# Moving the product bound of the open attention units, with its semaphore bookkeeping, from the vector engine to the GpSimd engine

A Trainium2 kernel in raw Bass, reviewed for correctness before it was run.

## The reference

~~~python
import numpy as np
import jax
import jax.numpy as jnp
def _softmax(x, axis=-1):
    return jax.nn.softmax(x, axis=axis)
def _gelu(x):
    return jax.nn.gelu(x, approximate=True)
def _silu(x):
    return jax.nn.silu(x)
def _sigmoid(x):
    return jax.nn.sigmoid(x)
def _layernorm(x, axis=-1, eps=1e-05):
    m = jnp.mean(x, axis=axis, keepdims=True)
    v = jnp.var(x, axis=axis, keepdims=True)
    return (x - m) / jnp.sqrt(v + eps)
def _scatter_add(tgt, idx, src, axis=0):
    return tgt.at[idx].add(src)
def _segment_sum(src, seg, n):
    return jax.ops.segment_sum(src, seg, n)
kernel_name = 'mk_seq_preln_d1_jaxref_r4_5a07e1'
def setup_inputs(seed: int=0):
    np.random.seed(seed)
    _w = jnp.asarray
    def _L0_attn_setup():
        import jax, jax.numpy as jnp
        import numpy as np
        EPS = 1e-05
        def exp_map_at_origin(v, c):
            sqrt_c = jnp.sqrt(c)
            v_norm = jnp.maximum(jnp.linalg.norm(v, axis=-1, keepdims=True), EPS)
            return 1.0 / sqrt_c * jnp.tanh(sqrt_c * v_norm) * (v / v_norm)
        def log_map_at_origin(y, c):
            sqrt_c = jnp.sqrt(c)
            y_norm = jnp.maximum(jnp.linalg.norm(y, axis=-1, keepdims=True), EPS)
            y_norm_clamped = jnp.minimum(y_norm, 1.0 / sqrt_c - EPS)
            return 1.0 / sqrt_c * jnp.arctanh(sqrt_c * y_norm_clamped) * (y / y_norm)
        def poincare_distance(x, y, c):
            sqrt_c = jnp.sqrt(c)
            xns = jnp.sum(x * x, axis=-1, keepdims=True)
            yns = jnp.sum(y * y, axis=-1, keepdims=True)
            xy = jnp.einsum('bhsd,bhtd->bhst', x, y)
            xnsb = xns
            ynsb = jnp.swapaxes(yns, -2, -1)
            diff_norm_sq = xnsb - 2.0 * xy + ynsb
            denom = jnp.maximum((1.0 - c * xnsb) * (1.0 - c * ynsb), EPS)
            arg = jnp.maximum(1.0 + 2.0 * c * diff_norm_sq / denom, 1.0 + EPS)
            return 1.0 / sqrt_c * jnp.arccosh(arg)
        key = jax.random.key(seed)
        ks = jax.random.split(key, 5)
        B, S, D = (2, 256, 256)
        x = jax.random.normal(ks[0], (B, S, D), dtype=jnp.float32)
        scale = 0.02
        W_q = scale * jax.random.normal(ks[1], (D, D), dtype=jnp.float32)
        W_k = scale * jax.random.normal(ks[2], (D, D), dtype=jnp.float32)
        W_v = scale * jax.random.normal(ks[3], (D, D), dtype=jnp.float32)
        W_o = scale * jax.random.normal(ks[4], (D, D), dtype=jnp.float32)
        return {'x': x, 'W_q': W_q, 'W_k': W_k, 'W_v': W_v, 'W_o': W_o, 'log_c': jnp.zeros((), jnp.float32), 'beta': jnp.zeros((), jnp.float32), 'attention_bias': jnp.zeros((), jnp.float32)}
    _L0_attn_in = _L0_attn_setup()
    def _L0_ffn_setup():
        import jax, jax.numpy as jnp
        import numpy as np
        FEATURES = 256
        D_IN = 256
        def fp8_gemm_optimized(x, input_scale, kernel, kernel_scale):
            s_in = input_scale[0]
            s_k = kernel_scale[0]
            x_q = (x.astype(jnp.float32) / s_in).astype(jnp.float8_e4m3fn)
            k_q = (kernel.astype(jnp.float32) / s_k).astype(jnp.float8_e4m3fn)
            y = jnp.dot(x_q.astype(jnp.float32), k_q.astype(jnp.float32), preferred_element_type=jnp.float32)
            return y * (s_in * s_k)
        key = jax.random.key(seed)
        kx, kk, kb = jax.random.split(key, 3)
        x = jax.random.normal(kx, (4, 2048, D_IN), dtype=jnp.float32)
        limit = np.sqrt(6.0 / (D_IN + FEATURES)).astype(np.float32)
        kernel = jax.random.uniform(kk, (D_IN, FEATURES), dtype=jnp.float32, minval=-limit, maxval=limit).astype(jnp.bfloat16)
        input_scale = jnp.ones((1,), dtype=jnp.float32)
        kernel_scale = jnp.ones((1,), dtype=jnp.float32)
        bias = jnp.zeros((FEATURES,), dtype=jnp.bfloat16)
        return {'x': x, 'kernel': kernel, 'input_scale': input_scale, 'kernel_scale': kernel_scale, 'bias': bias}
    _L0_ffn_in = _L0_ffn_setup()
    _d = {'L0_attn_x': _L0_attn_in['x'], 'L0_attn_W_q': _L0_attn_in['W_q'], 'L0_attn_W_k': _L0_attn_in['W_k'], 'L0_attn_W_v': _L0_attn_in['W_v'], 'L0_attn_W_o': _L0_attn_in['W_o'], 'L0_attn_log_c': _L0_attn_in['log_c'], 'L0_attn_beta': _L0_attn_in['beta'], 'L0_attn_attention_bias': _L0_attn_in['attention_bias'], 'L0_ffn_kernel': _L0_ffn_in['kernel'], 'L0_ffn_input_scale': _L0_ffn_in['input_scale'], 'L0_ffn_kernel_scale': _L0_ffn_in['kernel_scale'], 'L0_ffn_bias': _L0_ffn_in['bias']}
    _x0 = _d['L0_attn_x']
    _d['L0_attn_x'] = jax.random.normal(jax.random.fold_in(jax.random.key(seed), 1), (8, 1024, 256), dtype=_x0.dtype)
    del _x0
    return _d
def reference(L0_attn_x, L0_attn_W_q, L0_attn_W_k, L0_attn_W_v, L0_attn_W_o, L0_attn_log_c, L0_attn_beta, L0_attn_attention_bias, L0_ffn_kernel, L0_ffn_input_scale, L0_ffn_kernel_scale, L0_ffn_bias):
    def _L0_attn_ref(x, W_q, W_k, W_v, W_o, log_c, beta, attention_bias):
        import jax, jax.numpy as jnp
        import numpy as np
        EPS = 1e-05
        def exp_map_at_origin(v, c):
            sqrt_c = jnp.sqrt(c)
            v_norm = jnp.maximum(jnp.linalg.norm(v, axis=-1, keepdims=True), EPS)
            return 1.0 / sqrt_c * jnp.tanh(sqrt_c * v_norm) * (v / v_norm)
        def log_map_at_origin(y, c):
            sqrt_c = jnp.sqrt(c)
            y_norm = jnp.maximum(jnp.linalg.norm(y, axis=-1, keepdims=True), EPS)
            y_norm_clamped = jnp.minimum(y_norm, 1.0 / sqrt_c - EPS)
            return 1.0 / sqrt_c * jnp.arctanh(sqrt_c * y_norm_clamped) * (y / y_norm)
        def poincare_distance(x, y, c):
            sqrt_c = jnp.sqrt(c)
            xns = jnp.sum(x * x, axis=-1, keepdims=True)
            yns = jnp.sum(y * y, axis=-1, keepdims=True)
            xy = jnp.einsum('bhsd,bhtd->bhst', x, y)
            xnsb = xns
            ynsb = jnp.swapaxes(yns, -2, -1)
            diff_norm_sq = xnsb - 2.0 * xy + ynsb
            denom = jnp.maximum((1.0 - c * xnsb) * (1.0 - c * ynsb), EPS)
            arg = jnp.maximum(1.0 + 2.0 * c * diff_norm_sq / denom, 1.0 + EPS)
            return 1.0 / sqrt_c * jnp.arccosh(arg)
        B, S, D = x.shape
        H = 16
        dh = D // H
        c = jax.nn.softplus(log_c)
        beta_pos = jax.nn.softplus(beta)
        def split_heads(t):
            return jnp.transpose(t.reshape(B, S, H, dh), (0, 2, 1, 3))
        q_t = split_heads(x @ W_q.T)
        k_t = split_heads(x @ W_k.T)
        v_t = split_heads(x @ W_v.T)
        q_h = exp_map_at_origin(q_t, c)
        k_h = exp_map_at_origin(k_t, c)
        v_h = exp_map_at_origin(v_t, c)
        dist = poincare_distance(q_h, k_h, c)
        scores = -beta_pos * dist - attention_bias
        weights = jax.nn.softmax(scores, axis=-1)
        v_tan = log_map_at_origin(v_h, c)
        out_tan = jnp.einsum('bhst,bhtd->bhsd', weights, v_tan)
        out_hyp = exp_map_at_origin(out_tan, c)
        out_heads_tan = log_map_at_origin(out_hyp, c)
        concat = jnp.transpose(out_heads_tan, (0, 2, 1, 3)).reshape(B, S, D)
        return concat @ W_o.T
    def _L0_ffn_ref(x, kernel, input_scale, kernel_scale, bias):
        import jax, jax.numpy as jnp
        import numpy as np
        FEATURES = 256
        D_IN = 256
        def fp8_gemm_optimized(x, input_scale, kernel, kernel_scale):
            s_in = input_scale[0]
            s_k = kernel_scale[0]
            x_q = (x.astype(jnp.float32) / s_in).astype(jnp.float8_e4m3fn)
            k_q = (kernel.astype(jnp.float32) / s_k).astype(jnp.float8_e4m3fn)
            y = jnp.dot(x_q.astype(jnp.float32), k_q.astype(jnp.float32), preferred_element_type=jnp.float32)
            return y * (s_in * s_k)
        dtype = jnp.bfloat16
        x = x.astype(dtype)
        orig_shape = x.shape
        x2 = x.reshape(-1, x.shape[-1])
        y = fp8_gemm_optimized(x2, input_scale, kernel, kernel_scale)
        y = y.astype(dtype) + bias
        return y.reshape(orig_shape[:-1] + (FEATURES,))
    x = L0_attn_x
    x = x + _L0_attn_ref(_layernorm(x, axis=-1), L0_attn_W_q, L0_attn_W_k, L0_attn_W_v, L0_attn_W_o, L0_attn_log_c, L0_attn_beta, L0_attn_attention_bias)
    x = x + _L0_ffn_ref(_layernorm(x, axis=-1), L0_ffn_kernel, L0_ffn_input_scale, L0_ffn_kernel_scale, L0_ffn_bias)
    return x
_drawn_inputs = setup_inputs
def setup_inputs(seed=0):
    import zlib
    import numpy as np
    out = dict(_drawn_inputs(seed))
    spreads = {'L0_ffn_bias': (0.0, 0.1)}
    factors = {'L0_attn_W_q': 8.0, 'L0_attn_W_k': 8.0, 'L0_attn_W_v': 6.168, 'L0_attn_W_o': 6.331}
    for name, (base, spread) in spreads.items():
        noise = np.random.default_rng([zlib.crc32(name.encode()), seed]).standard_normal(out[name].shape)
        drawn = base * np.exp(spread * noise) if base else spread * noise
        out[name] = jnp.asarray(drawn.astype(out[name].dtype))
    for name, factor in factors.items():
        out[name] = (out[name] * factor).astype(out[name].dtype)
    return out
~~~

## The kernel before

This version passed the check below.

Parts that the change does not touch are left out, as marked.

~~~python
import math
from contextlib import ExitStack
import concourse.bass as bass
from concourse import mybir
ALU = mybir.AluOpType
ACT = mybir.ActivationFunctionType
AX = mybir.AxisListType
F32 = mybir.dt.float32
BF16 = mybir.dt.bfloat16
I32 = mybir.dt.int32
P = 128
ACT_SET = "natural_log_exp_and_others"
EPS = 1e-5
U_EXACT = 500.0
A_FLOOR = 1e-8
THETA_MAX = 14.4
EXPONENT_MAX = 60.0
B, S, D = 8, 1024, 256
H, DH = 16, 16
HG, HPG = 4, 4
GT = 4
GTOK = GT * P
NG = B * S // GTOK
KT = S // P
RD = 18
RU = 19
HB = 32
NS = 16
VW = DH + NS
PW = 2 * DH + NS
STEPS = HG * KT
N = NG * STEPS
UNIT = 4
RING = 4
FLT_MAX = 3.4028234e38
BOTH = 2
EARLY = 4
PROJECT_SLOTS = 37
FINISH_SLOTS = 35
PROJECT_USES = {("X", 0): (4, BOTH), ("X", 1): (5, BOTH),
# ... lines 41 to 45 left out
TOLD = 12
FINISH_USES = {("T", 0): (13, BOTH), ("T", 1): (14, BOTH), ("W", 0): (15, BOTH), ("W", 1): (16, BOTH),
               ("W", 2): (17, BOTH), ("W", 3): (19, BOTH),
               ("Q", 0): (30, BOTH), ("Y", 0): (31, 0), ("Y", 1): (31, 1)}
BARE = (6,)
SHORT_SLOTS = {20: (20, 21, 22), 21: (23, 24), 22: (25,), 23: (26, 27), 24: (28, 29), 25: (30,), 26: (), 27: (31, 32), 28: (33,),
               29: (34,), 30: (), 31: ()}
SUM_STEPS = 10
FIRST_USES = {("A", 0): (2, 0), ("R", 4): (2, 0), ("A", 1): (2, 0), ("R", 5): (3, BOTH), ("R", 6): (6, BOTH),
              ("R", 7): (14, BOTH), ("R", 0): (17, BOTH), ("R", 1): (19, BOTH), ("R", 2): (20, BOTH),
              ("R", 3): (21, BOTH)}
SECOND_USES = dict(PROJECT_USES)
# ... lines 58 to 60 left out
FIRST_FILLS = ([("X", 0, 0, 6), ("X", 0, 1, 7)] + [("M", 0, i, (2, 3, 4, 5, 6, 7, 2, 3)[i]) for i in range(8)]
# ... lines 62 to 64 left out
FIRST_PLACE = {(kind, n, i): j for j, (kind, n, i, bank) in enumerate(FIRST_FILLS)}
# ... lines 66 to 79 left out
def quantise_e4m3fn(v, steps, values, spare, spare2, out):
# ... lines 81 to 83 left out
    steps(v.tensor_tensor(out, spare2, spare, ALU.subtract))
def hold(eng, passed):
    eng.sem_inc(passed, 1)
def _sb(nc, ctx, name, shape, dt=F32):
    return ctx.enter_context(nc.sbuf_tensor(name, shape, dt))
def _sem(nc, ctx, name):
    return ctx.enter_context(nc.semaphore(name))
def setup_stage(nc, ctx, g, scratch, kraw, kval, ktmp, ktmp2):
# ... lines 92 to 107 left out
    def sync_kernel(sp):
        sp.dma_start(kraw, g.ffn_w.rearrange("(c p) d -> p c d", p=P)).then_inc(k_in, 16)
    def pool_first(pool):
        step = Steps(pool, g_steps, 0)
        step.mark(pool.memset(g.ident[:, :], 0.0))
        step.mark(pool.memset(g.ident_b[:, :], 0.0))
        step.mark(pool.memset(g.sel[:, :], 0.0))
        pool.memset(ones_r, 1.0).then_inc(consts, 1)
        pool.memset(ones_rb, 1.0).then_inc(consts, 1)
        step.settle()
        for m in (g.ident, g.ident_b):
# ... lines 119 to 153 left out
    def vector(v):
# ... lines 155 to 158 left out
        step(v.tensor_scalar(t[:, 20:22], t[:, 0:2], -1.0, None, ALU.mult))
        v.tensor_tensor(t[:, 6:8], t[:, 0:2], t[:, 20:22], ALU.min).then_inc(to_act, 1)
        step(v.tensor_scalar(t[:, 22:24], t[:, 0:2], 0.0, None, ALU.max))
        v.wait_ge(to_dve, 2)
# ... lines 163 to 201 left out
SEED = 1597463007.0
# ... lines 203 to 225 left out
def project_stage(nc, ctx, g, a, uses):
# ... lines 227 to 255 left out
    OWN = {0: 9, 1: 10, 9: 2, 12: 2, 15: 2, 17: 3, 18: 7, 19: 3, 21: 2, 22: 4, 23: 5, 24: 4}
    PER = sum(OWN.values())
    def pool_zero(pool, setup):
        step = Steps(pool, zeroed, 0)
        pool.wait_ge(xn_rdy, 1)
        step(pool.memset(rows[:, :, :, :, DH:], 0.0))
        step(pool.memset(a.vals[:, :, :, :, DH:VW], 0.0))
        step(pool.memset(rows[:, 0, :, :, 16:17], 1.0))
        step(pool.memset(rows[:, 1, :, :, 17:18], -1.0))
        setup.await_eab(pool)
        for kt in range(KT):
            for half in range(2):
# ... lines 268 to 270 left out
    ZEROED = 4 + NS
    def sync(sp, n, k):
# ... lines 273 to 275 left out
        if k == 36:
# ... lines 277 to 288 left out
            sp.wait_ge(rows_rdy, 2 * n + 2)
            sp.dma_start(g.rk_d[b, :, :, kts], a.rk[:, b % 2, :, kts]).then_inc(a.stored, 16)
    def first_sync(sp, which):
        if which == 0:
# ... lines 293 to 373 left out
    def copy(v, n, key):
# ... lines 375 to 388 left out
        elif kind == "R":
            qk, hg = i // HG, i % HG
            if i == 0 and n >= 3:
                v.wait_ge(a.pv_done, STEPS * (n - 2))
                v.wait_ge(a.stored, 64 * n)
            if qk == 0:
# ... lines 395 to 402 left out
        else:
# ... lines 404 to 406 left out
            if n:
                v.sem_inc(a.b7_copied, 1)
            for j, (uq, uk) in enumerate(pairs):
                step.mark(v.tensor_tensor(prod[:, j, :], amx[:, uq, 0:H], amx[:, uk, H:], ALU.mult))
# ... lines 411 to 415 left out
            for j, (uq, uk) in enumerate(pairs):
                o = ((2 * b + uq) * 2 + uk) * HG
                step.mark(v.tensor_scalar(a.opens[:, o:o + HG], prod[:, j, 0:HG], EPS, None, ALU.is_gt))
            step.settle()
            assert step.n == (4 if u == 0 else 10)
            v.sem_inc(a.open_rdy, 1)
    def scalar(act, n, k):
        if k == 21:
            act.wait_ge(n_rdy, n + 1)
            act.activation(e[:, :, :], nrm[:, :, :], ACT.Exp, scale=g.M2SC).then_inc(e_rdy, 1)
    def first_vector(v, n, step):
# ... lines 427 to 430 left out
        v.wait_ge(reduced, GT * n + GT)
        step(v.tensor_scalar(ss[:, :, :], ss[:, :, :], EPS * EPS, None, ALU.max))
        for k in (18, 19, 35):
            if k == 35 and n == 0:
# ... lines 435 to 448 left out
    def vector(v, n, k, first=None):
# ... lines 450 to 453 left out
        if k == 0:
# ... lines 455 to 463 left out
            step.settle()
            step(v.tensor_scalar(veps[:, :], mv[:, :, 1], EPS, None, ALU.add))
        if k == 1:
            root_guess(v, step, veps[:, :], rstd[:, :])
# ... lines 468 to 473 left out
        if k in (9, 12, 15, 17):
# ... lines 475 to 479 left out
            if t == GT - 1:
                step(v.tensor_scalar(ss[:, :, :], ss[:, :, :], EPS * EPS, None, ALU.max))
        if k == 18:
            root_guess(v, step, ss[:, :, :], y[:, :, :])
# ... lines 484 to 487 left out
        if k == (31 if n == 2 else 35):
            step = first or Steps(v, g_steps, 2 * (n - 2))
            step(v.tensor_scalar(vg[:, :, :], y[:, :, 2 * H:], g.ZS, 1.0, ALU.mult, ALU.min))
            step(v.tensor_scalar(vg[:, :, :], vg[:, :, :], g.EAB, None, ALU.mult))
            if b >= 2:
                v.wait_ge(a.pv_done, 2 * STEPS * (b - 1))
                v.wait_ge(a.stored, 64 * n)
            for odd in range(2):
# ... lines 496 to 514 left out
        if k == 24:
# ... lines 516 to 518 left out
            step.mark(v.tensor_copy(rows[:, 0, :, :, 18], rp[:, :, 0:H]))
            step.mark(v.tensor_copy(a.rk[:, b % 2, :, u * GT:(u + 1) * GT], rp[:, :, H:].rearrange("p t h -> p h t")))
            step.mark(v.tensor_scalar(rows[:, 1, :, :, 16], tt[:, :, H:], -1.0, None, ALU.mult))
            if n >= 2:
# ... lines 523 to 533 left out
def finish_stage(nc, ctx, g, prefix, on, b7_filled, b7_copied, uses):
# ... lines 535 to 546 left out
    vf, sp1, sp2 = xt[:, :, :].rearrange("p t d -> p (t d)"), sq[:, :, :, :].rearrange("p t h d -> p (t h d)"), \
        ocT[:, :, :].rearrange("p c n -> p (c n)")
    (f_in, oc_rdy, xq_rdy, yb_rdy, res_rdy, res_out, steps_v) = (_sem(nc, ctx, prefix + n) for n in (
        "in", "oc", "xq", "yb", "res", "out", "steps_v"))
    psb = g.ps[:, 7, :].bitcast(BF16)
    OWN = {3: 1, 4: 2, 6: 11, 15: 1, 16: 1, 17: 1, 19: 1, 21: 5, 22: 10, 23: 4, 24: 2, 25: 2, 27: 2, 33: 1}
    PER = sum(OWN.values())
# ... lines 554 to 610 left out
    def vector(v, n, k, on_rdy=None):
# ... lines 612 to 616 left out
        if k == 4:
            step(v.tensor_reduce(ss[:, :, :], sq[:, :, :, :], AX.X, ALU.add))
            step(v.tensor_scalar(ss[:, :, :], ss[:, :, :], EPS * EPS, None, ALU.max))
        if k == 6:
            root_guess(v, step, ss[:, :, :], y[:, :, :])
            newton(v, step, ss[:, :, :], y[:, :, :], y2[:, :, :], 3)
            step(v.tensor_scalar(y[:, :, :], y[:, :, :], g.ZS, 1.0, ALU.mult, ALU.min))
        if k == 7:
            v.tensor_tensor(scaled[:, :, :, :].rearrange("p t h d -> p (t h) d"),
# ... lines 626 to 632 left out
        if k == 21:
# ... lines 634 to 636 left out
            step.settle()
            step(v.tensor_scalar(veps[:, :], mv[:, :, 1], EPS, None, ALU.add))
        if k == 22:
            root_guess(v, step, veps[:, :], rstd[:, :])
# ... lines 641 to 666 left out
    (l_steps, l_scaled, l_filled, l_act, l_vec) = (
        _sem(nc, ctx, prefix + "last_" + n) for n in ("steps", "scaled", "filled", "act", "vec"))
    LAST_OWN = {27: 1, 28: 2, 29: 7, 30: 4}
    LAST = NG - 1
# ... lines 671 to 676 left out
    def last_heads(v, step, hs, pieces):
# ... lines 678 to 680 left out
        if 28 in pieces:
            step(v.tensor_reduce(ss[:, :, hs], sq[:, :, hs, :], AX.X, ALU.add))
            step(v.tensor_scalar(ss[:, :, hs], ss[:, :, hs], EPS * EPS, None, ALU.max))
        if 29 in pieces:
            root_guess(v, step, ss[:, :, hs], y[:, :, hs])
            newton(v, step, ss[:, :, hs], y[:, :, hs], y2[:, :, hs], 2)
        if 30 in pieces:
            newton(v, step, ss[:, :, hs], y[:, :, hs], y2[:, :, hs], 1)
            step(v.tensor_scalar(y[:, :, hs], y[:, :, hs], g.ZS, 1.0, ALU.mult, ALU.min))
        if 31 in pieces:
            v.tensor_tensor(scaled[:, :, hs, :], on[:, :, hs, :],
# ... lines 692 to 746 left out
    def last_vector(v, largest_weight, general_flag):
# ... lines 748 to 761 left out
        step.settle()
        step(v.tensor_scalar(veps[:, :], mv[:, :, 1], EPS, None, ALU.add))
        root_guess(v, step, veps[:, :], rstd[:, :])
        newton(v, step, veps[:, :], rstd[:, :], rtmp[:, :], 3)
# ... lines 766 to 790 left out
    p.last_early, p.last_sync, p.last_tensor = last_early, last_sync, last_tensor
    p.last_scalar, p.last_vector = last_scalar, last_vector
    p.xt, p.xb, p.sq, p.ocT = xt, xb, sq, ocT
    return p
def emit_layer(nc, g):
    with ExitStack() as ctx:
        def sb(name, shape, dt=F32):
            return _sb(nc, ctx, name, shape, dt)
        a = Shared()
        a.q_T = sb("q_T", [P, 3, HG, GTOK])
        a.k_T = sb("k_T", [P, 2, HG, S])
        a.vals = sb("vals", [P, 2, KT, H // 2, PW])
        a.rk = sb("rk", [P, 2, H, KT])
        a.opens = sb("opens", [1, NG * 2 * HG], I32)
        rqb = sb("rqb", [P, HPG, GTOK])
        U = sb("U", [P, RING, HPG, GTOK])
        OTs = sb("OTs", [P, GTOK])
        den = sb("den", [P, GT * HPG])
        on = sb("on", [P, GT, H, DH])
        cm = sb("cm", [P, NG * HG])
        past, red, ones_c = sb("past", [P, 1]), sb("red", [P, 2]), sb("ones_c", [P, 1])
        names = ("d_rdy", "freed", "exp_done", "pv_done", "ot_done", "on_done", "open_rdy", "b7_filled",
                 "b7_copied", "stored", "m_rdy", "past_rdy", "sum_steps", "max_steps",
                 "flag_ps", "ln_open", "rqb_in")
        (d_rdy, freed, exp_done, a.pv_done, ot_done, on_done, a.open_rdy, a.b7_filled, a.b7_copied,
         a.stored, m_rdy, past_rdy, sum_steps, max_steps, flag_ps, ln_open, rqb_in) = (
            _sem(nc, ctx, "at_" + n) for n in names)
        passed_v, passed_act = (_sem(nc, ctx, "at_passed_" + n) for n in ("v", "act"))
        pv_done = a.pv_done
        LAST = NG - 1
        def in_step(G, s, half):
            found = []
            if s % KT == SUM_STEPS % KT and half == 0:
                x = HG * G + (s - SUM_STEPS) // KT
                if 0 <= x < NG * HG and G < NG:
                    found.append(("S", x // HG, x % HG))
            found += [(kind, n, i) for n, k in finished(G, s) for kind, i in at(FINISH_USES, k, half)]
            found += [(kind, n, i) for n, k in projected(G, s) for kind, i in at(project_uses(n), k, half)]
            if G == 0:
                found += [(kind, 1, i) for kind, i in at(FIRST_USES, s, half)]
            return found
        def projected(G, s):
            slots = [(2, k) for k in ([], [], [0, 1], [2, 3])[s]] if G == 0 and s < 4 else [(2, STEPS * G + s)]
            slots += [(n, STEPS * (G + 2 - n) + s + EARLY) for n in range(3, NG)]
            return [(n, k) for n, k in slots if 0 <= k < PROJECT_SLOTS]
        def project_uses(n):
            return SECOND_USES if n == 2 else PROJECT_USES
        def finished(G, s):
            slots = [(n, STEPS * (G - 1 - n) + s) for n in range(LAST - 1)]
            slots += [(LAST - 1, k) for k in SHORT_SLOTS.get(s, (s,)) if G == LAST]
            return [(n, k) for n, k in slots if 0 <= k < FINISH_SLOTS]
        uses = Uses()
        first_use = {}
        for n in range(N):
            first_use[n] = len(uses.place)
            for half in range(2):
                for key in in_step(n // STEPS, n % STEPS, half):
# ... lines 848 to 855 left out
        QUERY_STEP, KERNEL_STEP = 3, 12
        def split(n):
            return n // STEPS, (n % STEPS) // KT, n % KT
        def banks(n):
            return (2 if n % 2 else 0), 1
        def place(n, h):
            return (h + 2) % HPG if n % 2 else h
        def chunk(n):
            return g.ps[:, 2 * (n % 2):2 * (n % 2) + 4, :].rearrange("p b n -> p (b n)")
        def opened(n):
            G, hg, kt = split(n)
            return (G * 2 + kt // UNIT) * HG + hg
        def flags_of(n):
            G, hg, kt = split(n)
            return max(G, 2 * (G // 2) + kt // UNIT) + 1
        def await_flag(eng, name):
            eng.wait_ge(max_steps, 5)
            g.needed[name] = eng.value_load(g.flag[0:1, 0:1], min_val=0, max_val=2 * P)
        g.needed = {}
        with nc.Block() as block:
            @block.sync
            def _(sp):
                def load_rq(x):
# ... lines 879 to 882 left out
                    if x:
                        sp.wait_ge(m_rdy, KT * x)
                        sp.wait_ge(rqb_in, 16 * x)
                    rq = g.q_d[b, RU - 1::HB, hg, u * GTOK:(u + 1) * GTOK]
                    sp.dma_start(rqb[:, :, :], rq.unsqueeze(0).broadcast_to([P, HPG, GTOK])).then_inc(rqb_in, 16)
                project.first_sync(sp, 0)
                setup.sync(sp)
                project.first_sync(sp, 1)
                setup.sync_kernel(sp)
                project.first_sync(sp, 2)
                project.sync(sp, 0, 36)
                load_rq(0)
                for n in range(N):
                    G, s = n // STEPS, n % STEPS
                    if n % KT == UNIT and n + KT < N:
                        load_rq(n // KT + 1)
                    if n == 21:
                        project.sync(sp, 1, 36)
                    if n == N - 3:
                        finish.sync(sp, LAST, 2)
                    for m, k in finished(G, s):
                        finish.sync(sp, m, k)
                    for m, k in projected(G, s):
                        project.sync(sp, m, k)
                finish.last_sync(sp, await_flag)
                sp.wait_ge(a.stored, 64 * NG)
            @block.gpsimd
            def _(pool):
                setup.pool_first(pool)
                project.pool_zero(pool, setup)
            @block.tensor
            def _(pe):
                def turned(n, i):
                    if n == 0:
                        pe.wait_ge(project.p_copied, FIRST_PLACE["R", n, i] + 1)
                    else:
                        pe.wait_ge(a.b7_copied, uses.after(("R", n, i)))
                def distances(n, second):
                    if n >= N:
                        return
                    G, hg, kt = split(n)
                    b, pair = G // 2, banks(n)[second]
                    if not second:
                        turned(G, hg)
                        turned(2 * b + kt // 4, HG + hg)
                    if second and n >= 1:
                        pe.wait_ge(freed, n)
                    if not second and n >= 2:
                        pe.wait_ge(freed, n - 1)
                    for i in range(2):
                        h = 2 * second + i
                        ins = pe.matmul(g.ps[:, 2 * pair + i, :], a.k_T[HB * h:HB * h + RD, b % 2, hg, kt * P:(kt + 1) * P],
                                        a.q_T[HB * h:HB * h + RD, G % 3, hg, :], start=True, stop=True)
                    if second:
                        ins.then_inc(d_rdy, 1)
                def values(n):
                    G, hg, kt = split(n)
                    b = G // 2
                    pe.wait_ge(exp_done, n + 1)
                    pe.wait_ge(project.v_rdy, 2 * (2 * b + kt // 4 + 1))
                    if n == 0:
                        pe.wait_ge(project.p_copied, FIRST_PLACE["R", 0, 7] + 1)
                    if kt == 0 and n >= KT:
                        pe.wait_ge(ot_done, n // KT)
                    for h in range(HPG):
                        ins = pe.matmul(g.ps[HB * h:HB * h + VW, 6, :], a.vals[:, b % 2, kt, (hg * HPG + h) // 2, DH * (h % 2):DH * (h % 2) + VW],
                                        U[:, n % RING, place(n, h), :], start=kt == 0, stop=kt == KT - 1)
                    ins.then_inc(pv_done, 1)
                def turn_sums(G, hg):
                    x = HG * G + hg
# ... lines 953 to 1020 left out
            def _(act):
# ... lines 1022 to 1027 left out
                def other_copies():
                    first_copies("R", 0, (1, 2, 3, 5, 6, 7))
                def log(n, is_open):
                    if is_open:
                        act.wait_ge(freed, n + 1)
                        act.activation(U[:, n % RING], U[:, n % RING], ACT.Ln, scale=-2.0, bias=1.0).then_inc(ln_open, 1)
                    else:
                        act.wait_ge(d_rdy, n + 1)
                        if n >= RING:
                            act.wait_ge(pv_done, n - RING + 1)
                        act.activation(U[:, n % RING].rearrange("p b n -> p (b n)"), chunk(n), ACT.Ln,
                                       scale=-2.0 / EPS, bias=1.0).then_inc(freed, 1)
                def power(n, *logs):
                    for done in logs:
                        act.wait_ge(done, n + 1)
                    act.activation(U[:, n % RING], U[:, n % RING], ACT.Exp, scale=exponent).then_inc(exp_done, 1)
                def unit(n0, is_open):
                    if is_open and n0:
                        power(n0 - 1, freed, ln_open)
                    if is_open and n0 == 0:
                        other_copies()
                        project.scalar(act, 1, 21)
                    for n in range(n0, n0 + UNIT):
                        G, s = n // STEPS, n % STEPS
                        if is_open and n > n0:
                            power(n - 1, ln_open)
                        log(n, is_open)
                        if not is_open and n > n0:
                            power(n - 1, freed)
                        if not is_open and n == 0:
                            other_copies()
                            project.scalar(act, 1, 21)
                        if not is_open and n == n0:
                            if n0:
                                power(n0 - 1, freed, ln_open)
                            act.sem_inc(ln_open, UNIT)
                        for m, k in projected(G, s):
                            project.scalar(act, m, k)
# ... lines 1066 to 1072 left out
                first_copies("M", 1, range(2, 8))
                setup.await_constants(act)
                act.activation(past[:, :], g.NEGB, ACT.Exp, scale=math.log(2.0 * U_EXACT + 1.0)).then_inc(past_rdy, 1)
                act.reg_load(exponent, g.NEGB[0:1, :].bitcast(I32))
                first_copies("R", 0, (4, 0))
                for n0 in range(0, N, UNIT):
                    o = opened(n0)
                    act.wait_ge(a.open_rdy, flags_of(n0))
                    hold(act, passed_act)
                    is_open = act.value_load(a.opens[0:1, o:o + 1], min_val=0, max_val=1)
                    with act.If(is_open > 0):
                        unit(n0, True)
                    with act.Else():
                        unit(n0, False)
                power(N - 1, freed, ln_open)
                finish.last_scalar(act)
                await_flag(act, "scalar")
            @block.vector
            def _(v):
                first = Steps(v, project.p_steps, 0)
                first.mark(v.memset(ones_c[:, :], 1.0))
                is_open = v.alloc_register("is_open")
                def load_flag(n0):
                    o = opened(n0)
                    v.wait_ge(a.open_rdy, flags_of(n0))
                    hold(v, passed_v)
                    v.reg_load(is_open, a.opens[0:1, o:o + 1])
                def bound(n):
                    G, hg, kt = split(n)
                    if n >= RING:
                        v.wait_ge(pv_done, n - RING + 1)
                    for h in range(HPG):
                        ins = v.tensor_scalar(U[:, n % RING, place(n, h), :], rqb[:, h, :],
                                              a.rk[:, (G // 2) % 2, hg * HPG + h, kt:kt + 1],
                                              1.0 / EPS, ALU.mult, ALU.min)
                    ins.then_inc(m_rdy, 1)
                def clamp(n):
                    v.wait_ge(m_rdy, n + 1)
                    v.wait_ge(d_rdy, n + 1)
                    all4 = U[:, n % RING].rearrange("p b n -> p (b n)")
                    v.tensor_tensor(all4, all4, chunk(n), ALU.mult).then_inc(freed, 1)
                def copy_sums(x):
                    v.wait_ge(pv_done, KT * (x + 1))
                    if x >= 1:
                        v.wait_ge(a.b7_filled, uses.after(("S", (x - 1) // HG, (x - 1) % HG)))
                    v.tensor_copy(OTs[:, :], g.ps[:, 6, :]).then_inc(ot_done, 1)
                def normalise(G, hg):
                    x = HG * G + hg
                    step = Steps(v, sum_steps, 2 * x)
                    pairs = g.ps[:, 7, :].rearrange("p (a r) -> p a r", r=2 * VW)
                    sums = pairs[:, :, DH:DH + 2 * NS].rearrange("p a (b r) -> p a b r", b=2)
                    v.wait_ge(a.b7_filled, uses.after(("S", G, hg)))
                    step(v.tensor_reduce(den[:, :].rearrange("p (a b) -> p a b", b=2), sums, AX.X, ALU.add))
                    v.tensor_reduce(cm[:, x:x + 1], pairs[:, :, DH:DH + 2 * NS], AX.XY, ALU.max)
                    step(v.reciprocal(den[:, :], den[:, :]))
                    for odd in range(2):
                        v.tensor_tensor(on[:, :, hg * HPG + odd:(hg + 1) * HPG:2, :],
                                        pairs[:, :, odd * (2 * VW - DH):odd * (2 * VW - DH) + DH].rearrange(
                                            "p (t c) r -> p t c r", t=GT),
                                        den[:, odd::2].rearrange("p (t c) -> p t c", t=GT).unsqueeze(3).broadcast_to(
                                            [P, GT, HPG // 2, DH]), ALU.mult).then_inc(on_done, 1)
                    v.wait_ge(on_done, 2 * x + 2)
                    v.sem_inc(a.b7_copied, 1)
                def copy(kind, n, i):
                    if kind == "S":
                        normalise(n, i)
                    elif (kind, i) in FINISH_USES:
                        finish.copy(v, n, (kind, i))
                    else:
                        project.copy(v, n, (kind, i))
                def rest(n):
                    G, s = n // STEPS, n % STEPS
                    for key in in_step(G, s, 0):
                        copy(*key)
                    for key in in_step(G, s, 1):
                        copy(*key)
                    if n % KT == 0 and n >= KT:
                        copy_sums(n // KT - 1)
                    for m, k in finished(G, s):
                        finish.vector(v, m, k)
                    for m, k in projected(G, s):
                        project.vector(v, m, k)
                    if G == LAST:
                        finish.last_early(v, s)
                    if n == QUERY_STEP:
                        project.scale_rows(v, 1, (0,))
                    if n == KERNEL_STEP:
                        setup.vector_kernel(v)
                def unit(n0, products):
                    for n in range(n0, n0 + UNIT):
                        if products:
                            bound(n)
                            clamp(n)
                        if n == n0 + UNIT - 1 and UNIT <= n < N - 1:
                            load_flag(n + 1)
                        if n:
                            rest(n - 1)
                        if n == UNIT - 1:
                            load_flag(n + 1)
                for k in range(3):
                    project.vector(v, 0, k, first)
                setup.vector(v)
                for k in range(3):
                    project.vector(v, 1, k, first)
                project.first_vector(v, 0, first)
                for i in range(2):
                    project.copy(v, 0, ("A", i))
                project.first_vector(v, 1, first)
                load_flag(0)
                for n0 in range(0, N, UNIT):
                    with v.If(v.snap(is_open, min_val=0, max_val=1) > 0):
                        v.wait_ge(rqb_in, 16 * (n0 // KT + 1))
                        unit(n0, True)
                    with v.Else():
                        v.sem_inc(m_rdy, UNIT)
                        unit(n0, False)
                rest(N - 1)
                def largest_weight():
                    v.wait_ge(past_rdy, 1)
                    v.tensor_scalar(red[:, 1:2], g.NEGB, -EXPONENT_MAX / THETA_MAX, None, ALU.is_lt).then_inc(max_steps, 1)
                    v.tensor_reduce(red[:, 0:1], cm[:, :], AX.X, ALU.max).then_inc(max_steps, 1)
                    v.wait_ge(max_steps, 2)
                    v.tensor_scalar(red[:, 0:1], red[:, 0:1], past[:, :], None, ALU.is_gt).then_inc(max_steps, 1)
                    v.wait_ge(max_steps, 3)
                    v.tensor_tensor(red[:, 0:1], red[:, 0:1], red[:, 1:2], ALU.add).then_inc(max_steps, 1)
                def general_flag():
                    v.wait_ge(flag_ps, 1)
                    v.tensor_copy(g.flag[:, :], g.ps[0:1, 0, 0:1]).then_inc(max_steps, 1)
                copy_sums(NG * HG - 1)
                normalise(LAST, HG - 1)
                finish.last_vector(v, largest_weight, general_flag)
                await_flag(v, "vector")
def finish_again(nc, ctx, g):
    b7_filled, b7_copied, o_in = (_sem(nc, ctx, "rf_" + n) for n in ("filled", "copied", "o_in"))
    on = _sb(nc, ctx, "rf_on", [P, GT, H, DH])
    uses = Uses()
    for n in range(NG):
        for k in range(FINISH_SLOTS):
            for half in range(2):
                for kind, i in at(FINISH_USES, k, half):
                    uses.add((kind, n, i))
    finish = finish_stage(nc, ctx, g, "rf_", on, b7_filled, b7_copied, uses)
# ... lines 1215 to 1233 left out
def emit_general(nc, g):
    with ExitStack() as ctx:
# ... lines 1236 to 1241 left out
        X, Z, T = sb("X", [P, S]), sb("Z", [P, S]), sb("T", [P, S])
        WT = sb("WT", [P, KT, P])
        Og, rsum = sb("Og", [P, DH]), sb("rsum", [P, 1])
        gin, p_rdy, v_rdy, a_rdy, gout = (_sem(nc, ctx, "ge_" + n) for n in ("in", "p_rdy", "v_rdy", "a_rdy", "out"))
        passed_sp = _sem(nc, ctx, "ge_passed_sp")
        gv, ga, ga_ones = (_sem(nc, ctx, "ge_" + n) for n in ("v_steps", "a_steps", "ones"))
        GIN = 16 * 4
        finish, again_sync, again_tensor, again_vector = finish_again(nc, ctx, g)
        def steps(eng, name, body, stored=None, ahead=None, again=None):
            with eng.If(g.needed[name] > 0):
                if ahead is not None:
                    ahead()
                with eng.Fori(0, B) as b:
                    with eng.Fori(0, HG) as hg:
                        with eng.Fori(0, HPG // 2) as c:
                            with eng.Fori(0, 2) as odd:
                                with eng.Fori(0, KT) as t:
                                    body(b, hg, c, odd, t, (((b * HG + hg) * 2 + c) * 2 + odd) * KT + t)
                if stored is not None:
# ... lines 1261 to 1264 left out
                if stored is not None:
                    eng.wait_ge(finish.stored, 16 * NG)
        with nc.Block() as block:
            @block.sync
            def _(sp):
                def body(b, hg, c, odd, t, n):
                    sp.wait_ge(gout, 16 * (n + 1))
                    hold(sp, passed_sp)
                    sp.dma_start(Qs[0:RU, :], g.q_d[bass.ds(b, 1), bass.ds((c * 2 + odd) * HB, RU), bass.ds(hg, 1),
                                                    bass.ds(t * P, P)].rearrange("a r c s -> (a r) (c s)")).then_inc(gin, 16)
# ... lines 1275 to 1280 left out
                    sp.wait_ge(v_rdy, 8 * n + 8)
                    hold(sp, passed_sp)
                    sp.dma_start(g.o_d[bass.ds(b, 1), bass.ds(t, 1), :, bass.ds(((hg * 2 + c) * 2 + odd) * DH, DH)].rearrange(
                        "a c p d -> (a c p) d"), Og[:, :]).then_inc(gout, 16)
                sp.sem_inc(gout, 16)
                steps(sp, "sync", body, gout, again=again_sync)
            @block.tensor
# ... lines 1288 to 1324 left out
            def _(v):
# ... lines 1326 to 1331 left out
                def body(b, hg, c, odd, t, n):
# ... lines 1333 to 1339 left out
                    v.wait_ge(v_rdy, 8 * n + 2)
                    step(v.tensor_scalar(T[:, :], g.ps[:, 2:4, :].rearrange("p a k -> p (a k)"), rqc[:, :], 1.0 / EPS,
                                         ALU.mult, ALU.min))
                    step(v.tensor_tensor(T[:, :], T[:, :], g.ps[:, 0:2, :].rearrange("p a k -> p (a k)"), ALU.mult))
                    step(v.tensor_scalar(X[:, :], T[:, :], -2.0, 1.0, ALU.mult, ALU.add))
                    v.tensor_scalar(X[:, :], X[:, :], 1.0 + EPS, None, ALU.max).then_inc(v_rdy, 1)
                    v.wait_ge(v_rdy, 8 * n + 3)
                    step(v.tensor_scalar(T[:, :], X[:, :], -1.0, None, ALU.add))
# ... lines 1348 to 1350 left out
                    v.wait_ge(a_rdy, 3 * n + 2)
                    step(v.tensor_reduce(least[:, :], X[:, :], AX.X, ALU.min))
                    step(v.tensor_scalar(shift[:, :], least[:, :], g.NEGB, -1.0, ALU.mult, ALU.mult))
                    v.sem_inc(v_rdy, 1)
                    v.wait_ge(p_rdy, 3 * n + 2)
                    v.tensor_copy(WT[:, :, :].rearrange("p k q -> p (k q)"),
# ... lines 1357 to 1361 left out
def layer_kernel(nc, x, W_q, W_k, W_v, W_o, log_c, beta, attention_bias, ffn_w, input_scale, kernel_scale,
# ... lines 1363 to 1369 left out
    g.q_d = nc.dram_tensor("q_scratch", [B, P, HG, S], F32, kind="Internal").ap()
    g.k_d = nc.dram_tensor("k_scratch", [B, P, HG, S], F32, kind="Internal").ap()
    g.v_d = nc.dram_tensor("v_scratch", [B, P, KT, H // 2 * PW], F32, kind="Internal").ap()
    g.rk_d = nc.dram_tensor("rk_scratch", [B, P, H, KT], F32, kind="Internal").ap()
    g.o_d = nc.dram_tensor("o_scratch", [B, KT, P, D], F32, kind="Internal").ap()
    with ExitStack() as root:
        def sb(name, shape, dt=F32):
            return root.enter_context(nc.sbuf_tensor(name, shape, dt))
# ... lines 1378 to 1385 left out
        g.ps = root.enter_context(nc.psum_tensor("ps", [P, 8, 512], F32))
# ... lines 1387 to 1391 left out
_INS = ["L0_attn_x", "L0_attn_W_q", "L0_attn_W_k", "L0_attn_W_v", "L0_attn_W_o", "L0_attn_log_c", "L0_attn_beta",
        "L0_attn_attention_bias", "L0_ffn_kernel", "L0_ffn_input_scale", "L0_ffn_kernel_scale", "L0_ffn_bias"]
def kernel(**inputs):
# ... lines 1395 to 1399 left out
    for name in _INS:
# ... lines 1401 to 1404 left out
        args.append(nc.dram_tensor(f"in_{name}_dram", a.shape, mybir.dt.from_np(a.dtype), kind="ExternalInput").ap())
    shape = inputs["L0_attn_x"].shape
    args.append(nc.dram_tensor("out_0_dram", shape, F32, kind="ExternalOutput").ap())
# ... lines 1408 to 1411 left out
~~~

## The change

The change takes `bound(n)`, which writes min(rq·rk, 1/EPS) into the ring buffer `U`, off the busy vector engine and gives it to GpSimd, which is idle after its setup memsets. GpSimd walks the same units of four steps, loads the same `opens` flag and writes the bounds where a unit is open. For a closed unit it only advances `m_rdy` by `UNIT`. The vector engine keeps `clamp` and waits on `m_rdy`, so the bounds can be prepared ahead of the products.

~~~diff
--- before.py
+++ after.py
@@ -814,9 +814,9 @@
                  "flag_ps", "ln_open", "rqb_in")
         (d_rdy, freed, exp_done, a.pv_done, ot_done, on_done, a.open_rdy, a.b7_filled, a.b7_copied,
          a.stored, m_rdy, past_rdy, sum_steps, max_steps, flag_ps, ln_open, rqb_in) = (
             _sem(nc, ctx, "at_" + n) for n in names)
-        passed_v, passed_act = (_sem(nc, ctx, "at_passed_" + n) for n in ("v", "act"))
+        passed_v, passed_act, passed_pool = (_sem(nc, ctx, "at_passed_" + n) for n in ("v", "act", "pool"))
         pv_done = a.pv_done
         LAST = NG - 1
         def in_step(G, s, half):
             found = []
@@ -909,8 +909,28 @@
             @block.gpsimd
             def _(pool):
                 setup.pool_first(pool)
                 project.pool_zero(pool, setup)
+                def bound(n):
+                    G, hg, kt = split(n)
+                    if n >= RING:
+                        pool.wait_ge(pv_done, n - RING + 1)
+                    for h in range(HPG):
+                        ins = pool.tensor_scalar(U[:, n % RING, place(n, h), :], rqb[:, h, :],
+                                                 a.rk[:, (G // 2) % 2, hg * HPG + h, kt:kt + 1],
+                                                 1.0 / EPS, ALU.mult, ALU.min)
+                    ins.then_inc(m_rdy, 1)
+                for n0 in range(0, N, UNIT):
+                    o = opened(n0)
+                    pool.wait_ge(a.open_rdy, flags_of(n0))
+                    hold(pool, passed_pool)
+                    is_open = pool.value_load(a.opens[0:1, o:o + 1], min_val=0, max_val=1)
+                    with pool.If(is_open > 0):
+                        pool.wait_ge(rqb_in, 16 * (n0 // KT + 1))
+                        for n in range(n0, n0 + UNIT):
+                            bound(n)
+                    with pool.Else():
+                        pool.sem_inc(m_rdy, UNIT)
             @block.tensor
             def _(pe):
                 def turned(n, i):
                     if n == 0:
@@ -1096,17 +1116,8 @@
                     o = opened(n0)
                     v.wait_ge(a.open_rdy, flags_of(n0))
                     hold(v, passed_v)
                     v.reg_load(is_open, a.opens[0:1, o:o + 1])
-                def bound(n):
-                    G, hg, kt = split(n)
-                    if n >= RING:
-                        v.wait_ge(pv_done, n - RING + 1)
-                    for h in range(HPG):
-                        ins = v.tensor_scalar(U[:, n % RING, place(n, h), :], rqb[:, h, :],
-                                              a.rk[:, (G // 2) % 2, hg * HPG + h, kt:kt + 1],
-                                              1.0 / EPS, ALU.mult, ALU.min)
-                    ins.then_inc(m_rdy, 1)
                 def clamp(n):
                     v.wait_ge(m_rdy, n + 1)
                     v.wait_ge(d_rdy, n + 1)
                     all4 = U[:, n % RING].rearrange("p b n -> p (b n)")
@@ -1160,9 +1171,8 @@
                         setup.vector_kernel(v)
                 def unit(n0, products):
                     for n in range(n0, n0 + UNIT):
                         if products:
-                            bound(n)
                             clamp(n)
                         if n == n0 + UNIT - 1 and UNIT <= n < N - 1:
                             load_flag(n + 1)
                         if n:
@@ -1180,12 +1190,10 @@
                 project.first_vector(v, 1, first)
                 load_flag(0)
                 for n0 in range(0, N, UNIT):
                     with v.If(v.snap(is_open, min_val=0, max_val=1) > 0):
-                        v.wait_ge(rqb_in, 16 * (n0 // KT + 1))
                         unit(n0, True)
                     with v.Else():
-                        v.sem_inc(m_rdy, UNIT)
                         unit(n0, False)
                 rest(N - 1)
                 def largest_weight():
                     v.wait_ge(past_rdy, 1)
~~~

## The check

The check is the build for the chip, then a run in the instruction-level simulator with its race detector on. The run must end, and the outputs must be finite and agree with the reference within bounds. The ways it can end:

A. it passes
B. a data race: two accesses to the same memory (SBUF, PSUM or DRAM) that nothing orders, a PSUM bank conflict among them
C. a semaphore race: a wait that different increments can meet, or an increment or clear that is not ordered with a wait and can change what the wait sees
D. deadlock or hang: instructions wait on each other for ever, whether the build finds the cycle, the simulator stops, or the run times out
E. NaN or inf turns up in an output or on the way
F. wrong values: finite, but they differ from the reference by more than the check allows
G. a read of memory that was never written or still holds another tile's data, or an access out of bounds
H. the build refuses the kernel: no space, an operand or instruction that the hardware rules do not allow, or a check of the builder such as low-precision accumulation
I. the chip stops the program with an error

## The review, before the run

**`m_rdy`: the riskiest place.** It now has two kinds of increment on GpSimd. One is `ins.then_inc(m_rdy, 1)` on the last `tensor_scalar` of each `bound`, which fires when that instruction completes. The other is the bare `pool.sem_inc(m_rdy, UNIT)` in the Else.

The Trainium skill's page "PSUM — Partial Sum Buffer" says semaphore ops run on the sequencer. The sequencer waits only until earlier engine instructions are dispatched, not until they complete.

Take an open unit n0 followed by a closed unit.
- GpSimd issues `bound(n0+3)`, four instructions over 512 fp32 elements each.
- It then reaches the next iteration. `open_rdy` has usually been met already, so it runs `hold`, `value_load` and the Else.
- Nothing there waits for `bound(n0+3)`.
- With that bound still in flight, `m_rdy` is n0+3, and the bare increment takes it to n0+7.
- The vector engine's `v.wait_ge(m_rdy, n + 1)` in `clamp(n0+3)` wants n0+4. Either increment can meet it.

If the bare one meets it, `clamp` multiplies a `U` slot that GpSimd is still writing. The wait on `d_rdy` does not close this, because the matrix engine's distances do not depend on `bound`.

`load_rq` has the same weakness. `sp.wait_ge(m_rdy, KT * x)` can be met early when the last unit of block x-1 is open and the next unit is closed. The DMA would then overwrite `rqb` under GpSimd's reads.

The old code had no such window. `clamp(n0+3)` on the vector engine waited for `m_rdy >= n0+4` before the next unit's `v.sem_inc(m_rdy, UNIT)`. The scalar engine keeps the same discipline: `power(n0 - 1, freed, ln_open)` waits for all earlier `ln_open` counts before `act.sem_inc(ln_open, UNIT)`.

**Do the inputs mix open and closed units?** A unit appears to be open when max(1-c|q|²)·max(1-c|k|²) exceeds 1e-5 for some head.
- q and k entries have deviation 0.02·8·16 = 2.56, c is ln 2, and 1-tanh² ≈ 4e^(-2z).
- The product passes 1e-5 only when |q|+|k| is below about 8.6, that is 3.35 deviations for two 16-dimensional norms.
- Over 512×512 pairs and four heads this gives roughly 0.1 expected pairs per unit.

Among 128 units a handful are probably open and most closed, so open-to-closed transitions should occur.

**Checked and found safe**
- Totals: each unit adds exactly 4 on either branch, 512 in all. No wait is starved.
- `U` reuse: `pool.wait_ge(pv_done, n - RING + 1)` covers the matrix engine's read of step n-4, and transitively the scalar engine's work on it.
- Four instructions with one increment: each GpSimd core takes instructions in order, so completion of the last covers the first three. None reads another's output.
- `a.rk` read: `open_rdy >= flags_of(n0)` covers projects G and 2b+kt//4. The flags appear to follow the `rk` copy on the vector engine; the omitted lines hide the exact slots.
- `a.rk` overwrite: project 4 writes buffer 0 at G=2, step 20, after all clamps of G=0 and 1.
- `rqb` arrival: the `rqb_in` wait moved with `bound`. Each load waits for the previous one.
- `a.opens`: each element has its own column, and `hold` puts the wait ahead of `value_load`.
- Deadlock: GpSimd needs only flags, `rqb_in` and `pv_done` of earlier steps. No cycle appears.
- Operand rules and numerics: all operands are SBUF fp32, and shapes and arithmetic are unchanged. GpSimd touches no PSUM here.
- Port sharing with the vector engine costs time only.

**Least trust:** `pool.sem_inc(m_rdy, UNIT)` without a prior wait on GpSimd's own bounds. It could be reported as a data race on `U` or `rqb`.

A 0.20, B 0.16, C 0.53, D 0.03, E 0.01, F 0.03, G 0.01, H 0.02, I 0.01

Forecast: C

## The result

The version produced NaN or inf.

~~~text
NonfiniteError: dt.float32@U_set+4096:[[8192, 128], [1, 2048]]_acted has 65536 nan elements, 25%
~~~

## The repair

A later version passed the same check. Against the failing version:

~~~diff
--- before.py
+++ after.py
@@ -923,18 +923,20 @@
                     o = opened(n0)
                     pool.wait_ge(a.open_rdy, flags_of(n0))
                     hold(pool, passed_pool)
                     is_open = pool.value_load(a.opens[0:1, o:o + 1], min_val=0, max_val=1)
                     with pool.If(is_open > 0):
                         pool.wait_ge(rqb_in, 16 * (n0 // KT + 1))
                         for n in range(n0, n0 + UNIT):
                             bound(n)
                     with pool.Else():
+                        if n0:
+                            pool.wait_ge(m_rdy, n0)
                         pool.sem_inc(m_rdy, UNIT)
             @block.tensor
             def _(pe):
                 def turned(n, i):
                     if n == 0:
                         pe.wait_ge(project.p_copied, FIRST_PLACE["R", n, i] + 1)
                     else:
                         pe.wait_ge(a.b7_copied, uses.after(("R", n, i)))
                 def distances(n, second):
~~~

## Why

**Fault.** In the failing version GpSimd raises `m_rdy` in two ways. A bound raises it on completion, with `ins.then_inc(m_rdy, 1)`. A closed unit raises it with the bare `pool.sem_inc(m_rdy, UNIT)`. Once past the first two units, nothing makes the bare increment wait until the bounds of an earlier open unit have completed.

**Which memory.** The report names `U_set+4096:[[8192, 128], [1, 2048]]`. `U` is `[P, RING, HPG, GTOK]`, which is 4·4·512 = 8192 elements per partition and 2048 per ring slot. Offset 4096 is therefore slot 2, a step n with n % `RING` = 2. The 65536 NaN elements are 128·512, as many as one of the four heads in that slot holds.

**An order of events that fits the report.** Units start at multiples of 4, so slot 2 belongs to step n0+2 of an open unit n0.
- Bounds n0 and n0+1 have completed, so `m_rdy` is n0+2. Bounds n0+2 and n0+3 are issued but not finished.
- The next unit is closed. Its bare increment takes `m_rdy` to n0+6.
- `clamp(n0+2)` waits for n0+3 and is released. It multiplies `U` by `chunk(n)` and raises `freed`.
- One head's `tensor_scalar` lands after the clamp and before the logarithm. That head now holds the raw bound, without the product.
- The scalar engine's `log` itself waits only for `freed`, then runs `ACT.Ln, scale=-2.0, bias=1.0`.

By the reference, the bound stands for min(1/denominator, 1/EPS). Both factors of the denominator are at most 1, so the bound is at least 1. The argument 1 − 2·bound is at most −1 everywhere in that head, and its logarithm is NaN for all 65536 elements. A head that was clamped with stale weights would stay finite, because `chunk` is not positive. That fits NaN in one whole head and nowhere else.

Never-written memory in `U` does not explain it. The only unit with unwritten slots is n0 = 0. The next unit's flag needs `open_rdy` at 2. The second project's `A` copies sit at step 2 of `FIRST_USES`, so they run in `rest(2)`, after `clamp(3)`.

**Repair.** `pool.wait_ge(m_rdy, n0)`, under `if n0:`, stands before the bare increment. The units before n0 contribute exactly n0 counts, so the wait passes only when every earlier bound has completed. Each value of `m_rdy` then again means that those steps are done. This cures the order and does not merely silence the check. It also closes the early release of `load_rq` through `sp.wait_ge(m_rdy, KT * x)`. The repair changes nothing else. The moved `rqb_in` wait, `passed_pool` and the body of `bound` play no part.

**Not settled.** The message does not give the unit, the head, or how many heads had landed before the clamp. It does not show whether the race detector would have complained later in the run. The definition of `rp`, from which the bound is built, is left out.

## On a chip

Yes, it can do harm on a chip. The Trainium skill's page "PSUM — Partial Sum Buffer" says a sequencer instruction's increment can fire while earlier engine work is still in flight, so the clamp can run early and wrong values can reach the sums. The pages do not say what the chip's logarithm returns for a negative argument. How often the timing would allow it on silicon is not shown.

## The review in hindsight

The review named the cause and the missing wait, but chose C and gave E one percent. The step that stopped short is "`clamp` multiplies a `U` slot that GpSimd is still writing". It put most of its weight on a race being reported, and did not follow the slot to its next reader.

That reader was printed: `ACT.Ln, scale=-2.0, bias=1.0` after `act.wait_ge(freed, n + 1)`. The late write leaves a positive bound of at least 1 where a non-positive product belongs. The logarithm's argument is then at most −1, so NaN from a late write in that window could be worked out from the printed lines and the reference before any run.

The trace also considered only `bound(n0+3)` in flight, which is slot 3. The report names slot 2, so GpSimd was two bounds behind. Each bound is four instructions, and the GpSimd queue depth of 8 given in the skill pages leaves room for that.

## What to carry to other kernels

When work moves to another engine, check every bare semaphore increment that shares a counter with completion increments. The old engine may have ordered them through a wait that did not move with the work. Make the bare increment wait until the counter has reached the full count of the earlier work. After finding such a window, put the late value into the next reader's formula: a logarithm can turn a misplaced value into NaN before a race is reported.
